# A change to a kernel

A Trainium2 kernel in raw Bass for eight cores. Each change is traced through the code before it is run; then its result is given, and at the end why.

## The inputs

From the reference program:

~~~python
kernel_name = 'mk_seq_preln_d1_jaxref_1024_e91f5b'
~~~

The reference program's inputs, by name, type and shape, before any split over the cores:

~~~text
L0_attn_x: float32 [8, 2048, 1024]
L0_attn_time_decay: float32 [1024]
L0_attn_time_first: float32 [1024]
L0_attn_time_mix_k: float32 [1, 1, 1024]
L0_attn_time_mix_v: float32 [1, 1, 1024]
L0_attn_time_mix_r: float32 [1, 1, 1024]
L0_attn_W_key: float32 [1024, 1024]
L0_attn_W_value: float32 [1024, 1024]
L0_attn_W_receptance: float32 [1024, 1024]
L0_attn_W_output: float32 [1024, 1024]
L0_ffn_router_w: float32 [1024, 16]
L0_ffn_router_bias: float32 [16]
L0_ffn_expert_gate_w: float32 [15, 1024, 512]
L0_ffn_expert_up_w: float32 [15, 1024, 512]
L0_ffn_expert_down_w: float32 [15, 512, 1024]
L0_ffn_conv_w: float32 [512, 1024, 3]
L0_ffn_shared_up_w: float32 [1024, 512]
L0_ffn_shared_down_w: float32 [512, 1024]
~~~

## The kernel

This version passes the check below. Parts that the changes do not touch are left out, as marked.

~~~python
import numpy as np
import concourse.bass as bass
import concourse.mybir as mybir
from concourse.bass_utils import run_bass_kernel_spmd
from contextlib import ExitStack
F32 = mybir.dt.float32
BF16 = mybir.dt.bfloat16
I32 = mybir.dt.int32
U32 = mybir.dt.uint32
AF = mybir.ActivationFunctionType
OP = mybir.AluOpType
AX = mybir.AxisListType
B, T, C = 8, 2048, 1024
CC = 8
NT = T // 128
NCH = 4
NU = NCH * CC
# ... lines 18 to 21 left out
CAP = 320
# ... lines 23 to 28 left out
S_LAST = NCH - 1
NW = 4
BUF = [0, 1, 0, 1, 0, 1, 0, 1, 0, 1, 2, 0, 3, 1, 2]
# ... lines 32 to 35 left out
class Done:
    def __init__(self, sem, ms, px):
        self.sem, self.ms, self.px, self.v = sem, ms, px, 0
    def __call__(self, inst, key=None):
        inst.then_inc(self.sem, 1)
# ... lines 41 to 43 left out
def stages():
# ... lines 45 to 52 left out
    for e in range(NE):
        for ic in range(ICC):
            out += [("g", (("E", e), ic)), ("u", (("E", e), ic))]
            if e == 0:
                out.append(("sd", 4 + ic))
            if ic == 1 and e in (4, 5):
                out += [("sd", 2 * e), ("sd", 2 * e + 1)]
            if ic == 1 and e in (8, 9):
                out += [("sd", 2 * e - 4), ("sd", 2 * e - 3)]
# ... lines 62 to 65 left out
        out.append(("dn", e))
    return out
def build_one(ms, rec):
    nc = bass.Bass("TRN2", target_bir_lowering=False)
    def MS(key):
        return 1 if rec else ms[key]
    def dram(name, shape, dt=F32, kind="ExternalInput"):
        return nc.dram_tensor(name, shape, dt, kind=kind)
    x_d = dram("x", [T, C])
    wqkv_d = dram("wqkv", [CC, 128, 3 * C])
    wo_d = dram("wo", [128, CC * C])
# ... lines 77 to 83 left out
    su_d = dram("su", [128, ICC * C])
    sd_d = dram("sd", [128, ICC * C])
    rw_d = dram("rw", [128, CC * 16])
    wb_d = dram("wb_d", [len(CASTED), 128, 3 * 4096], BF16, "Internal")
    ln2_d = dram("ln2_d", [T + CAP, C], BF16, "Internal")
    l2T_d = dram("l2T_d", [NCH, 128, CC * 528], BF16, "Internal")
    tab_d = dram("tab_d", [NTAB + 2 * T, 2], F32, "Internal")
    xg_d = dram("xg_d", [NS + 2 * T, C], BF16, "Internal")
    yr_d = dram("yr_d", [NS + T, C], F32, "Internal")
    out_d = dram("out", [T + CAP, C], F32, "ExternalOutput")
    BASE = 16512
    pos = [BASE]
    def place(name, shape, dt, off=None):
        n = int(np.prod(shape[1:])) * (2 if dt == BF16 else 4)
        if off is None:
            off = pos[0]
            pos[0] += -(-n // 32) * 32
        return nc.alloc_sbuf_tensor_at(name, shape, dt, offset=off), off
    wqkv, o_a = place("wqkv", [128, CC, 3, CC, 128], BF16)
    mix0, o_m0 = place("mix0", [128, 3, CC, 512], BF16)
    mix1, o_m1 = place("mix1", [128, 3, CC, 512], BF16)
    mix = [mix0, mix1]
    wo, o_b = place("wo_sb", [128, CC, C], BF16)
    lnT, o_lt = place("lnT", [128, CC, 528], BF16)
    ln2T, o_l2 = place("ln2T", [128, CC, 528], BF16)
    yT0, o_y0 = place("yT0", [128, CC, 512], BF16)
    yT1, o_y1 = place("yT1", [128, CC, 512], BF16)
    yT = [yT0, yT1]
    xr0, o_x = place("xr0", [128, C], F32)
    xr1, _ = place("xr1", [128, C], F32)
    xr = [xr0, xr1]
# ... lines 115 to 127 stand in the diff
    rwS, _ = place("rw_sb", [128, CC, 16], BF16)
    ewt, _ = place("ewt", [128, CC], F32)
    eut, _ = place("eut", [128, CC], F32)
    epst, _ = place("epst", [128, 1], F32)
    car, _ = place("car", [128, CC, 2], F32)
    st1 = [place(f"st1_{i}", [128, 8], F32)[0] for i in range(2)]
    st2 = [place(f"st2_{i}", [128, 8], F32)[0] for i in range(2)]
    bns = [place(f"bns{i}", [128, 2, 6], F32)[0] for i in range(2)]
    lg, _ = place("lg", [128, 4, 16], F32)
    m8, _ = place("m8", [128, 4, 8], F32)
    i8, _ = place("i8", [128, 4, 8], U32)
    oh, _ = place("oh", [128, 4, 2, 16], F32)
    ohr, _ = place("ohr", [128, 4, 2, 16], F32)
    ohb, _ = place("ohb", [128, 4, 16], BF16)
    dl, _ = place("dl", [128, 4, 20], F32)
    cnt, _ = place("cnt", [128, 16], F32)
    ssum, _ = place("ssum", [128, 4], F32)
    okt, _ = place("okt", [128, NT, 2], F32)
    kpt, _ = place("kpt", [128, NT, 2], F32)
    slt, _ = place("slt", [128, NT, 2], F32)
    ef, _ = place("ef", [128, NT, 2], F32)
    rk, _ = place("rk", [128, NT, 2], F32)
    tks, _ = place("tks", [128, NT, 2, 2], F32)
    rowi, _ = place("rowi", [128, NT, 2], I32)
    w15, _ = place("w15", [128, NT], F32)
    flg, _ = place("flg", [128, 1], F32)
    flg_i, _ = place("flg_i", [128, 1], I32)
    assert pos[0] <= 212863, pos[0]
    w_off = [o_m0, o_m1, o_a, o_a + 24576]
    wt = [place(f"wt{j}", [128, 3 * 4096], BF16, w_off[j])[0] for j in range(NW)]
    cwS = [place(f"cwS{ic}", [128, 24, 128], BF16, o_a + 6144 * ic)[0] for ic in range(ICC)]
    suS, _ = place("suS", [128, ICC, CC, 128], BF16, o_a + 24576)
    sdS, _ = place("sdS", [128, ICC, C], BF16, o_a + 24576 + 8192)
    xg = [place(f"xg{j}", [128, NTT, C], BF16, o_b + 6144 * j)[0] for j in range(2)]
    l2r = [place(f"l2r{j}", [128, C], BF16, o_b + 12288 + 2048 * j)[0] for j in range(2)]
    lnS = [place("lnS0", [128, CC, 528], BF16, o_lt)[0], place("lnS1", [128, CC, 528], BF16, o_x)[0]]
    hS = [place(f"hS{j}", [128, ICC, 512], BF16, o_y0 + 4096 * j)[0] for j in range(2)]
    hE = [place(f"hE{j}", [128, ICC, CAP], BF16, o_y1 + 2560 * j)[0] for j in range(2)]
    tabS, _ = place("tabS", [128, NCOL, 2], F32, o_y1 + 5120)
    idxS, _ = place("idxS", [128, NCOL], I32, o_y1 + 5632)
# ... lines 168 to 174 stand in the diff
    fbx = [place(f"fbx{j}", [128, C], F32, o_a + 4096 * j)[0] for j in range(3)]
    fidx, _ = place("fidx", [128, 2, NT], I32, o_a + 12288)
    fidx1, _ = place("fidx1", [128, NT], I32, o_a + 12416)
    fwm, _ = place("fwm", [128, NT, 2], F32, o_a + 12480)
    fz, _ = place("fz", [128, C], F32, o_a + 16384)
# ... lines 180 to 186 left out
    EYE = tri[:, 256:384]
    wraw = tks[:, :, :, 1]
    cur = lnT[:, :, 16:528]
    prev = lnT[:, :, 15:527]
    def lns(q):
# ... lines 192 to 197 stand in the diff
        return wt[BUF[e]][:, 8192:12288].rearrange("p (k o) -> p k o", k=ICC)
    plan = stages()
    gn = {}
    for what, a in plan:
        if what == "g":
            gn[a] = len(gn)
    with ExitStack() as st:
        sem = lambda n: st.enter_context(nc.semaphore(n))
        ps = st.enter_context(nc.psum_tensor("ps", [128, 8, 512], F32))
        pt = [ps[:, 6 + j, :].bitcast(BF16).rearrange("p (k t) -> p k t", k=CC) for j in range(2)]
        s_pe, s_dv, s_sc, s_pl = sem("s_pe"), sem("s_dv"), sem("s_sc"), sem("s_pl")
        s_par, s_cst, s_tri, s_rw, s_tk = sem("s_par"), sem("s_cst"), sem("s_tri"), sem("s_rw"), sem("s_tk")
        s_w = [sem(f"s_w{d}") for d in range(CC)]
# ... lines 211 to 220 stand in the diff
        s_ew = [[sem(f"s_ew{j}_{p}") for p in range(3)] for j in range(NW)]
        s_eb = [[sem(f"s_eb{j}_{p}") for p in range(3)] for j in range(NW)]
        s_ls = [sem(f"s_ls{i}") for i in range(2)]
        s_l2r = [sem(f"s_l2r{i}") for i in range(2)]
        s_t0, s_tb, s_tab, s_z = sem("s_t0"), sem("s_tb"), sem("s_tab"), sem("s_z")
        s_xg = [sem(f"s_xg{i}") for i in range(2)]
        s_acc = [sem(f"s_acc{i}") for i in range(NY)]
        s_fg, s_fs = sem("s_fg"), sem("s_fs")
        PE, DV, SC, PL = Done(s_pe, ms, "t"), Done(s_dv, ms, "v"), Done(s_sc, ms, "s"), Done(s_pl, ms, "p")
        def ytile(e, j):
            return e * NTT + j
        def w_here(eng, e, p):
            nth = len([f for f in range(e + 1) if BUF[f] == BUF[e] and (f in CASTED) == (e in CASTED)])
            eng.wait_ge((s_eb if e in CASTED else s_ew)[BUF[e]][p], 16 * nth)
# ... lines 235 to 241 stand in the diff
                    if BUF[e] == 3:
                        eng.wait_ge(s_pe, MS("t:sd15"))
            elif p < 2:
                eng.wait_ge(s_pe, MS(f"t:u{gn[(('E', f), 2 * p + 1)]}"))
            else:
                eng.wait_ge(s_pe, MS(f"t:d{ytile(f, NTT - 1)}_1"))
        def w_next(what, a):
            if what == "u" and a == (("S", S_LAST), ICC - 1):
                return [(BUF.index(2), p) for p in range(3)]
            if what == "sd" and a == NT - 1:
                return [(BUF.index(3), p) for p in range(3)]
            if what == "u" and a[0][0] == "E" and a[1] % 2 == 1:
                e, p = a[0][1], a[1] // 2
            elif what == "dn":
                e, p = a, 2
            else:
                return []
            return [(f, p) for f in range(e + 1, NE) if BUF[f] == BUF[e]][0:1]
        def acc_no(what, a):
            return acc_order.index((what, a))
        acc_order = []
        for what, a in plan:
            if what == "sd":
# ... lines 265 to 270 stand in the diff
            elif n >= 4:
                eng.wait_ge(s_pe, MS(f"t:u{gn[(('S', 1), ICC - 1)]}"))
        def acc_all(eng, n):
            for r in range(NY):
                k = (n - r + NY - 1) // NY
                if k > 0:
                    eng.wait_ge(s_acc[r], 16 * k)
        def acc_rows(eng, n):
            acc_all(eng, max([m + 1 for m in range(n) if acc_order[m][0] == "dn"], default=0))
# ... lines 280 to 282 left out
        def _(t):
            def unit(n):
                s, d, p = n // CC, n % CC, n % 2
                for b, key in enumerate(("k", "v", "r")):
# ... lines 287 to 290 left out
                    if b == 0 and n >= 1:
                        t.wait_ge(s_sc, MS(f"s:e{n - 1}"))
                    elif b == 1 and n >= 1:
                        t.wait_ge(s_dv, MS(f"v:ev{n - 1}"))
                    elif b == 2 and n >= 2:
                        t.wait_ge(s_dv, MS(f"v:y{n - 2}"))
                    bank = b if b < 2 else 2 + p
                    for kc in range(CC):
                        mm = t.matmul(ps[:, bank, :], wqkv[:, d, b, kc, :], mix[s % 2][:, b, kc, :],
                                      start=(kc == 0), stop=(kc == CC - 1))
                    PE(mm, f"{key}{n}")
            def turn1(g):
                t.wait_ge(s_sc, MS(f"s:ln1n{g}"))
# ... lines 304 to 310 left out
            def turn2(g):
                c, i = g // 4, g % 4
                t.wait_ge(s_sc, MS(f"s:ln2n{g}"))
                if g >= 1:
                    t.wait_ge(s_sc, MS(f"s:l2t{g - 1}"))
                for kc in range(CC):
                    mm = t.transpose(pt[1][:, kc, :], ln2tok[g % 2][:, 128 * kc:128 * (kc + 1)], EYE)
                PE(mm, f"T2_{g}")
            def wo_half(g, h):
# ... lines 320 to 324 left out
                if g >= 1:
                    t.wait_ge(s_dv, MS(f"v:x1_{g - 1}_{h}"))
                for kc in range(CC):
                    mm = t.matmul(ps[:, 4 + h, :], yT[c % 2][:, kc, 128 * i:128 * (i + 1)],
                                  wo[:, kc, 512 * h:512 * (h + 1)], start=(kc == 0), stop=(kc == CC - 1))
                PE(mm, f"wo{g}_{h}")
            def logits(c):
                if c == 0:
                    t.wait_ge(s_rw, 16)
                t.wait_ge(s_sc, MS(f"s:l2t{4 * c + 3}"))
# ... lines 335 to 349 left out
            def gate(a):
# ... lines 351 to 353 left out
                if n == 0:
                    t.wait_ge(s_sc, MS("s:e31"))
                elif n == 1:
                    t.wait_ge(s_dv, MS("v:y30"))
                else:
                    t.wait_ge(s_sc, MS(f"s:si{n - 2}"))
                if kind == "S":
                    if q == 0:
                        t.wait_ge(s_cw[ic], 16)
                    if ic == 0 and q < S_LAST:
                        t.wait_ge(s_ls[q % 2], 16 * (q // 2 + 1))
# ... lines 365 to 368 left out
                else:
                    if ic == 0:
                        last = ytile(q, NTT - 1)
                        t.wait_ge(s_sc, MS(f"s:xt{last - last % 2}"))
# ... lines 373 to 379 left out
            def up(a):
# ... lines 381 to 386 left out
                elif n == 1:
                    t.wait_ge(s_dv, MS("v:y31"))
# ... lines 389 to 398 left out
            def bank_read(h, what, a):
# ... lines 400 to 402 left out
                elif h == 0:
                    t.wait_ge(s_sc, MS(f"s:y{b}"))
                else:
                    t.wait_ge(s_dv, MS(f"v:yo{b}"))
            def shared_down(g):
# ... lines 408 to 414 left out
                t.wait_ge(s_dv, MS(f"v:h{gn[(('S', c), ICC - 1)]}"))
# ... lines 416 to 420 left out
            def turn_rows(e):
                t.wait_ge(s_xg[e % 2], 16 * NTT * (e // 2 + 1))
                for j, (o, w) in enumerate(TOKTILES):
                    q = ytile(e, j)
                    if q == 0:
                        t.wait_ge(s_dv, MS(f"v:rkf{S_LAST}"))
                    elif q == 1:
                        t.wait_ge(s_sc, MS("s:l2t15"))
                    elif q % 2 == 0:
                        t.wait_ge(s_sc, MS(f"s:xt{q - 2}"))
# ... lines 431 to 435 left out
            def down(e):
                w_here(t, e, 2)
                t.wait_ge(s_dv, MS(f"v:h{gn[(('E', e), ICC - 1)]}"))
# ... lines 439 to 466 left out
            for what, a in plan:
                if what == "g":
                    gate(a)
                elif what == "u":
                    up(a)
                elif what == "T2":
                    turn2(a)
                elif what == "wo":
                    wo_half(a, 0)
                    wo_half(a, 1)
                elif what == "lg":
                    logits(a)
                elif what == "rk":
                    ranks(a)
                elif what == "sd":
                    shared_down(a)
                elif what == "T":
                    turn_rows(a)
                elif what == "dn":
                    down(a)
        @blk.vector
        def _(v):
            def settle():
                v.wait_ge(s_dv, DV.v)
            def stats1(g):
# ... lines 492 to 495 left out
                if g >= 2:
                    v.wait_ge(s_sc, MS(f"s:ln1n{g - 2}"))
# ... lines 498 to 510 left out
            def mixmul(s, b):
                settle()
                for cc in range(CC):
                    DV(v.tensor_scalar(mix[s % 2][:, b, cc, :], mix[s % 2][:, 2, cc, :], TM(b, cc), None, OP.mult))
            def mixadd(s, b):
                settle()
                DV(v.tensor_tensor(mix[s % 2][:, b], mix[s % 2][:, b], prev, OP.add), f"x{'kvr'[b]}{s}")
            def y(n):
                s, d = n // CC, n % CC
# ... lines 520 to 531 stand in the diff
                    for i, h in WO_AT.get(e, []) if s >= 1 else []:
                        x1add(4 * (s - 1) + i, h)
                if n >= 2:
                    v.wait_ge(s_pl, MS(f"p:co{n - 2}"))
                DV(v.tensor_tensor_scan(PQ[p][:, 1, 1:513], decay, EV[p][:, 1, :], car[:, d, 1:2], OP.mult, OP.add), f"Q{n}")
                v.wait_ge(s_dv, MS(f"v:ev{n}"))
                DV(v.tensor_tensor_scan(PQ[p][:, 0, 1:513], decay, EV[p][:, 0, :], car[:, d, 0:1], OP.mult, OP.add), f"P{n}")
                if n >= 1:
                    y(n - 1)
# ... lines 541 to 557 stand in the diff
                    v.wait_ge(s_cst, 16)
                v.wait_ge(s_pe, MS(f"t:lg{c}"))
                DV(v.tensor_tensor(lg[:], ps[:, 6, 0:64].rearrange("p (a b) -> p a b", a=4),
                                   RB.unsqueeze(1).broadcast_to([128, 4, 16]), OP.add), f"lgev{c}")
                settle()
# ... lines 563 to 567 left out
                if c >= 1:
                    v.wait_ge(s_sc, MS(f"s:rex{c - 1}"))
# ... lines 570 to 578 left out
                DV(v.tensor_tensor(ohb[:], oh[:, :, 0, :], oh[:, :, 1, :], OP.add), f"oh{c}")
            def place_rows(c):
# ... lines 581 to 583 left out
                DV(v.tensor_tensor(lg[:], ps[:, 6, 0:64].rearrange("p (a b) -> p a b", a=4),
                                   cnt[:].unsqueeze(1).broadcast_to([128, 4, 16]), OP.add))
                settle()
                DV(v.tensor_tensor(cnt[:], cnt[:], ps[:, 6, 64:80], OP.add), f"rkf{c}")
                for i in range(2):
                    DV(v.tensor_tensor(ohr[:, :, i, :], oh[:, :, i, :], lg[:], OP.mult))
                v.wait_ge(s_sc, MS(f"s:rex{c}"))
                DV(v.tensor_reduce(ssum[:], dl[:, :, 0:16], AX.X, OP.add))
                v.wait_ge(s_dv, DV.v - 1)
                DV(v.tensor_reduce(rk[:, gs, :], ohr[:], AX.X, OP.add))
                v.wait_ge(s_dv, DV.v - 1)
                DV(v.scalar_tensor_tensor(ssum[:].unsqueeze(2), ssum[:].unsqueeze(2), 1e-6, dl[:, :, 16:17], OP.mult, OP.add))
                settle()
                DV(v.tensor_scalar(ssum[:], ssum[:], 1.0, None, OP.add))
# ... lines 598 to 603 left out
                DV(v.scalar_tensor_tensor(okt[:, gs, :], rk[:, gs, :], 255.5, okt[:, gs, :], OP.is_gt, OP.add))
                DV(v.scalar_tensor_tensor(slt[:, gs, :], rk[:, gs, :], float(NCOL // NTT), ef[:, gs, :], OP.mult, OP.add))
                DV(v.scalar_tensor_tensor(kpt[:, gs, :], ef[:, gs, :], NE - 0.5, kpt[:, gs, :], OP.is_lt, OP.mult))
                settle()
                DV(v.tensor_tensor(wraw[:, gs, 1:2], wraw[:, gs, 0:1], dl[:, :, 16:17], OP.mult), f"wr{c}")
                DV(v.tensor_scalar(okt[:, gs, :], okt[:, gs, :], float(1 - 128 * NCOL), None, OP.mult))
                settle()
                DV(v.scalar_tensor_tensor(slt[:, gs, :], slt[:, gs, :], float(NTT), okt[:, gs, :], OP.mult, OP.add))
                settle()
                DV(v.tensor_tensor(slt[:, gs, :], slt[:, gs, :], DUMP[:, gs, :], OP.subtract))
                DV(v.scalar_tensor_tensor(okt[:, gs, :], ef[:, gs, :], NE - 0.5, wraw[:, gs, :], OP.is_gt, OP.mult))
                settle()
                DV(v.tensor_tensor(slt[:, gs, :], slt[:, gs, :], kpt[:, gs, :], OP.mult))
                DV(v.tensor_tensor(w15[:, gs].unsqueeze(2), okt[:, gs, 0:1], okt[:, gs, 1:2], OP.add))
                settle()
                DV(v.tensor_tensor(rowi[:, gs, :], slt[:, gs, :], DUMP[:, gs, :], OP.add), f"rows{c}")
            def hmul(a):
                (kind, q), ic = a
                n = gn[a]
                v.wait_ge(s_sc, MS(f"s:si{n}"))
                v.wait_ge(s_pe, MS(f"t:u{n}"))
                pu = 2 * (n % 2) + 1
                if kind == "S":
                    if ic == 0:
                        v.wait_ge(s_pe, MS(f"t:sd{4 * (q - 2) + 3}" if q >= 2 else "t:wo11_1"))
# ... lines 629 to 633 left out
            def shared_out(g):
                n = acc_no("sd", g)
                v.wait_ge(s_pe, MS(f"t:sd{g}"))
# ... lines 637 to 655 left out
            DV(v.memset(ln2tok[0][:], 0.0), "zero")
            DV(v.memset(lnT[:, :, 15:16], 0.0))
            DV(v.memset(ln2T[:, :, 0:16], 0.0), "halo")
            DV(v.memset(car[:], 0.0))
            for i in range(2):
                DV(v.memset(PQ[i][:, :, 0:1], 0.0))
# ... lines 662 to 671 left out
            v.wait_ge(s_sc, MS("s:eu"))
            for s in range(NCH):
                for d in range(CC):
# ... lines 675 to 679 left out
                    if s < S_LAST:
# ... lines 681 to 696 left out
            for what, a in plan:
                if what == "u":
                    hmul(a)
                elif what == "wo":
                    x1add(a, 0)
                    x1add(a, 1)
                elif what == "lg":
                    top2(a)
                elif what == "rk":
                    place_rows(a)
                    if a == S_LAST:
# ... lines 708 to 710 left out
                        DV(v.tensor_copy(flg_i[:], flg[:]), "flag")
                elif what == "sd":
                    shared_out(a)
                elif what == "idx":
                    v.wait_ge(s_tab, 16)
# ... lines 716 to 723 stand in the diff
                elif what == "dn":
                    yout(a)
        @blk.scalar
        def _(s_):
            def ln_stats(src, scr, junk):
                SC(s_.activation(junk, src, AF.Copy, accum_out=scr[:, 0:1]))
                s_.wait_ge(s_sc, SC.v)
                SC(s_.activation(scr[:, 1:2], scr[:, 0:1], AF.Copy, scale=-1.0 / C))
                s_.wait_ge(s_sc, SC.v)
                SC(s_.activation(junk, src, AF.Square, bias=scr[:, 1:2], accum_out=scr[:, 2:3]))
                s_.wait_ge(s_sc, SC.v)
                SC(s_.activation(scr[:, 3:4], scr[:, 2:3], AF.Ln, scale=1.0 / C, bias=epst[:]))
                s_.wait_ge(s_sc, SC.v)
                SC(s_.activation(scr[:, 4:5], scr[:, 3:4], AF.Exp, scale=-0.5))
                s_.wait_ge(s_sc, SC.v)
                SC(s_.activation(scr[:, 5:6], scr[:, 1:2], AF.Copy, scale=scr[:, 4:5]))
            def first1(g):
                scr = st1[g % 2]
                s_.wait_ge(s_dv, MS(f"v:st{g}"))
                SC(s_.activation(scr[:, 3:4], scr[:, 7:8], AF.Ln, bias=epst[:]))
                SC(s_.activation(scr[:, 1:2], scr[:, 6:7], AF.Copy, scale=-1.0))
                s_.wait_ge(s_sc, SC.v - 1)
                SC(s_.activation(scr[:, 4:5], scr[:, 3:4], AF.Exp, scale=-0.5))
                s_.wait_ge(s_sc, SC.v)
                SC(s_.activation(scr[:, 5:6], scr[:, 1:2], AF.Copy, scale=scr[:, 4:5]))
            def stat1(g):
                s_.wait_ge(s_x[g % 2], 16 * ((g - 4) // 2 + 2))
                s_.wait_ge(s_pe, MS(f"t:T1_{g - 1}"))
                ln_stats(xr[g % 2][:], st1[g % 2], ln1tok[:])
            def norm1(g):
                s_.wait_ge(s_sc, SC.v)
                if g >= 1:
                    s_.wait_ge(s_pe, MS(f"t:T1_{g - 1}"))
                SC(s_.activation(ln1tok[:], xsrc(g)[:], AF.Identity, scale=st1[g % 2][:, 4:5], bias=st1[g % 2][:, 5:6]),
                   f"ln1n{g}")
            def stat2(g):
                s_.wait_ge(s_dv, MS(f"v:x1_{g}_1"))
                if g == 0:
                    s_.wait_ge(s_z, 16 * NTT)
# ... lines 763 to 777 stand in the diff
                if g == 0:
                    s_.wait_ge(s_dv, MS("v:halo"))
                s_.wait_ge(s_pe, MS(f"t:T2_{g}"))
                SC(s_.activation(ln2T[:, :, 16 + 128 * i:144 + 128 * i], pt[1], AF.Copy), f"l2t{g}")
# ... lines 782 to 793 stand in the diff
                s_.wait_ge(s_pe, MS(f"t:r{n}"))
                SC(s_.activation(ps[:, 2 + n % 2, :], ps[:, 2 + n % 2, :], AF.Exp, scale=-1.0), f"E{n}")
            def rec_(n):
                s_.wait_ge(s_dv, MS(f"v:D{n}"))
                SC(s_.activation(ps[:, 2 + n % 2, :], ps[:, 2 + n % 2, :], AF.Ln))
                s_.wait_ge(s_sc, SC.v)
                SC(s_.activation(ps[:, 2 + n % 2, :], ps[:, 2 + n % 2, :], AF.Exp, scale=-1.0), f"rec{n}")
            def rex(c):
                s_.wait_ge(s_dv, MS(f"v:dl{c}"))
                SC(s_.activation(dl[:, :, 0:17], dl[:, :, 0:17], AF.Exp), f"rex{c}")
# ... lines 804 to 810 stand in the diff
                w = 512 if a[0][0] == "S" else CAP
                SC(s_.activation(sg[n % 2][:, 0:w], ps[:, 2 * (n % 2), 0:w], AF.Silu), f"si{n}")
            def land_rows(e):
                for j, (o, w) in enumerate(TOKTILES):
                    q = ytile(e, j)
                    if q % 2 == 0:
                        s_.wait_ge(s_pe, MS(f"t:T{q}"))
                        SC(s_.activation(xgT[e % 2][:, :, o:o + w], pt[0][:, :, 0:w], AF.Copy), f"xt{q}")
            def yout(e):
                for j, (o, w) in enumerate(TOKTILES):
                    q = ytile(e, j)
                    n = acc_no("dn", q)
                    s_.wait_ge(s_pe, MS(f"t:d{q}_0"))
                    ring_free(s_, n)
                    SC(s_.activation(ysb[n % NY][0:w, 0:512], ps[0:w, 4, :], AF.Copy, scale=tabS[0:w, q, 1:2]), f"y{q}")
            s_.wait_ge(s_dv, MS("v:eps"))
            for g in range(4):
                first1(g)
                norm1(g)
            s_.wait_ge(s_par, 16)
            SC(s_.activation(ewt[:], par[:, 8:16], AF.Exp))
# ... lines 832 to 844 stand in the diff
                        land2(b + d - 6)
                    if s >= 2 and d == 0:
# ... lines 847 to 868 stand in the diff
                        stat1(a + 4)
                        norm1(a + 4)
            land2(10)
            for what, a in plan:
                if what == "g":
# ... lines 874 to 881 stand in the diff
                    st_ln2(a)
                elif what == "lg":
# ... lines 884 to 891 stand in the diff
                elif what == "dn":
                    yout(a)
        @blk.gpsimd
        def _(g_):
            pieces = [(k, p) for k in range(len(CASTED)) for p in range(3)]
            def to_bf16(m):
                k, p = pieces[m]
                g_.dma_start(wb_d[k][:, 4096 * p:4096 * (p + 1)], ew_d[CASTED[k]][:, 4096 * p:4096 * (p + 1)]
                             ).then_inc(s_wb[k], 16)
            def carry(n):
                d, p = n % CC, n % 2
                g_.wait_ge(s_dv, MS(f"v:dn{n}"))
                PL(g_.tensor_copy(car[:, d, :].unsqueeze(2), PQ[p][:, :, 512:513]), f"co{n}")
                if CC <= n + 2 < NU:
                    g_.wait_ge(s_pl, MS(f"p:co{n + 2 - CC}"))
                    PL(g_.tensor_copy(PQ[p][:, :, 0:1], car[:, (n + 2) % CC, :].unsqueeze(2)), f"ci{n + 2}")
            def table(c):
                g_.wait_ge(s_dv, MS(f"v:rows{c}"))
                if c == 0:
                    g_.wait_ge(s_t0, 16)
                for g in range(4 * c, 4 * c + 4):
                    for k in range(2):
                        g_.indirect_dma_start(tab_d[:], bass.IndirectOffsetOnAxis(ap=rowi[:, g, k:k + 1], axis=0),
                                              tks[:, g, k, :], None).then_inc(s_tb, 16)
            def expert_w(e, p):
                if e in CASTED:
                    return
                w_free(g_, e, p)
                g_.dma_start(wt[BUF[e]][:, 4096 * p:4096 * (p + 1)], ew_d[e][:, 4096 * p:4096 * (p + 1)]
                             ).then_inc(s_ew[BUF[e]][p], 16)
            def rows_in(e):
                if e == 0:
                    g_.wait_ge(s_dv, MS("v:idx"))
                    g_.wait_ge(s_pe, MS("t:wo15_1"))
                    for i in range(2):
                        g_.wait_ge(s_l2s[i], 16 * 8)
                if e >= 2:
                    g_.wait_ge(s_pe, MS(f"t:T{ytile(e - 2, NTT - 1)}"))
                for j, (o, w) in enumerate(TOKTILES):
                    q = ytile(e, j)
                    g_.indirect_dma_start(xg[e % 2][0:w, j, :], None, ln2_d[:],
                                          bass.IndirectOffsetOnAxis(ap=idxS[0:w, q:q + 1], axis=0)
                                          ).then_inc(s_xg[e % 2], 16)
# ... lines 935 to 942 stand in the diff
            def rows_add(e):
                acc_all(g_, acc_no("dn", ytile(e, 0)))
                for j, (o, w) in enumerate(TOKTILES):
                    q = ytile(e, j)
                    n = acc_no("dn", q)
                    g_.wait_ge(s_sc, MS(f"s:y{q}"))
                    g_.wait_ge(s_dv, MS(f"v:yo{q}"))
                    g_.indirect_dma_start(out_d[:], bass.IndirectOffsetOnAxis(ap=idxS[0:w, q:q + 1], axis=0),
                                          ysb[n % NY][0:w, :], None, compute_op=OP.add).then_inc(s_acc[n % NY], 16)
            g_.dma_start(tri[:], tri_d[:]).then_inc(s_tri, 16)
            for i in range(2):
                g_.wait_ge(s_x[i], 16)
                g_.wait_ge(s_x0[i], 16)
            for d in range(3):
                g_.dma_start(wqkv[:, d].rearrange("p b k o -> p (b k o)"), wqkv_d[d]).then_inc(s_w[d], 16)
            g_.dma_start(rwS[:].rearrange("p k o -> p (k o)"), rw_d[:]).then_inc(s_rw, 16)
            m = 0
            for n in range(NU):
                s, d = n // CC, n % CC
                if n + 3 < CC:
                    g_.wait_ge(s_pe, MS(f"t:k{n}"))
                    g_.dma_start(wqkv[:, n + 3].rearrange("p b k o -> p (b k o)"), wqkv_d[n + 3]).then_inc(s_w[n + 3], 16)
                if n == 5:
                    g_.dma_start(wo[:].rearrange("p k o -> p (k o)"), wo_d[:]).then_inc(s_wo, 16)
                if n in CAST_UNITS:
# ... lines 968 to 975 stand in the diff
                if n == 30:
                    g_.wait_ge(s_pe, MS("t:r29"))
                    g_.dma_start(suS[:].rearrange("p i k o -> p (i k o)"), su_d[:]).then_inc(s_su, 16)
                if n < NU - CC:
                    carry(n)
                elif n < NU - 2:
# ... lines 982 to 984 left out
            g_.wait_ge(s_pe, MS("t:r30"))
            g_.dma_start(sdS[:].rearrange("p k o -> p (k o)"), sd_d[:]).then_inc(s_sd, 16)
            for p in range(3):
                expert_w(1, p)
            for what, a in plan:
                if what == "rk":
                    table(a)
                elif what == "sd":
                    shared_add(a)
# ... lines 994 to 999 stand in the diff
                elif what == "dn":
                    rows_add(a)
                elif what == "u" and a[0][0] == "S" and m < len(pieces):
# ... lines 1003 to 1010 stand in the diff
            def ld_x(g):
                if g in (2, 3):
                    sy.dma_start(x1r[g - 2][:], x_d[128 * g:128 * (g + 1), :]).then_inc(s_x0[g - 2], 16)
                    return
                if g >= 4:
# ... lines 1016 to 1032 stand in the diff
                    sy.wait_ge(s_sc, MS("s:ln1n15"))
# ... lines 1034 to 1040 stand in the diff
                else:
                    sy.wait_ge(s_pe, MS("t:wo15_1"))
                sy.dma_start(l2r[g % 2][:], ln2_d[128 * g:128 * (g + 1), :]).then_inc(s_l2r[g % 2], 16)
            def expert_w(e, p):
                if e not in CASTED:
                    return
                sy.wait_ge(s_wb[CASTED.index(e)], 16 * 3)
                w_free(sy, e, p)
                sy.dma_start(wt[BUF[e]][:, 4096 * p:4096 * (p + 1)],
                             wb_d[CASTED.index(e)][:, 4096 * p:4096 * (p + 1)]).then_inc(s_eb[BUF[e]][p], 16)
            for g in range(4):
                ld_x(g)
            sy.dma_start(par[:], par_d[:]).then_inc(s_par, 16)
            sy.dma_start(cst[:], cst_d[:]).then_inc(s_cst, 16)
            sy.dma_start(tks[:].rearrange("p a b c -> p (a b c)"), tk_d[:]).then_inc(s_tk, 16)
            sy.dma_start(tab_d[0:NTAB, :].rearrange("(p a) c -> p (a c)", p=128),
                         tab0_d.rearrange("(p a) c -> p (a c)", p=128)).then_inc(s_t0, 16)
            ld_x(4)
            ld_x(5)
            sy.wait_ge(s_dv, MS("v:zero"))
            for o, w in TOKTILES:
                sy.dma_start(ln2_d[T + o:T + o + w, :], ln2tok[0][0:w, :]).then_inc(s_z, 16)
            for s in range(NCH):
# ... lines 1064 to 1099 stand in the diff
                if what == "sd" and a + 2 < NT:
                    ld_l2r(a + 2)
                elif what == "idx":
                    sy.wait_ge(s_tb, 16 * 2 * NT)
                    sy.wait_ge(s_pe, MS("t:wo15_1"))
                    sy.dma_start(tabS[:].rearrange("p a c -> p (a c)"),
                                 tab_d[0:NTAB, :].rearrange("(p a) c -> p (a c)", p=128)).then_inc(s_tab, 16)
                for e, p in w_next(what, a):
                    expert_w(e, p)
        main.close()
        def landed(eng, s_dma, n):
            eng.wait_ge(s_dma, 16 * n)
            if s_dma is s_fg:
                eng.dma_reset(range(s_dma.num, s_dma.num + 1))
            eng.sem_clear(s_dma)
            nc.all_engine_barrier()
        def slots(v, gs, settle):
# ... lines 1117 to 1120 left out
            v.scalar_tensor_tensor(okt[:, gs, :], rk[:, gs, :], -0.5, okt[:, gs, :], OP.is_gt, OP.mult)
            v.tensor_scalar(kpt[:, gs, :], ef[:, gs, :], NE - 0.5, None, OP.is_gt)
            v.scalar_tensor_tensor(slt[:, gs, :], ef[:, gs, :], float(CAP), rk[:, gs, :], OP.mult, OP.add)
            settle()
            v.tensor_tensor(slt[:, gs, :], slt[:, gs, :], tokb, OP.subtract)
            v.scalar_tensor_tensor(okt[:, gs, :], kpt[:, gs, :], 0.5, okt[:, gs, :], OP.is_lt, OP.mult)
            settle()
            v.tensor_tensor(slt[:, gs, :], slt[:, gs, :], okt[:, gs, :], OP.mult)
            v.tensor_tensor(fwm[:, gs, :], wraw[:, gs, :], okt[:, gs, :], OP.mult)
            settle()
            v.tensor_tensor(fidx[:, :, gs].rearrange("p c t -> p t c"), slt[:, gs, :], tokb, OP.add)
            v.scalar_tensor_tensor(kpt[:, gs, 1:2], okt[:, gs, 1:2], float(-T), slt[:, gs, 1:2], OP.mult, OP.add)
            settle()
            v.scalar_tensor_tensor(fidx1[:, gs].unsqueeze(2), kpt[:, gs, 1:2], float(T), tokb[:, :, 1:2], OP.add, OP.add)
        everyone = slice(0, NT)
        most = nc.values_load(flg_i[0:1, 0:1])
        with nc.If(most > CAP):
# ... lines 1138 to 1147 left out
            with nc.Fori(0, PASSES - 1):
                nc.all_engine_barrier()
                nc.vector.tensor_scalar(rk[:], rk[:], float(-CAP), None, OP.add)
# ... lines 1151 to 1192 left out
                for g in range(NT):
                    rows = slice(128 * g, 128 * (g + 1))
                    nc.gpsimd.dma_start(fbx[0][:], out_d[rows, :]).then_inc(s_fg, 16)
# ... lines 1196 to 1204 left out
                    nc.sync.dma_start(out_d[rows, :], fbx[0][:]).then_inc(s_fs, 16)
# ... lines 1206 to 1256 left out
~~~

## The check

Each version is built for the chip and then run in the instruction-level simulator with its race detector on. The run must end, and the outputs must be finite and agree with the reference within bounds. A version can fail by a data race, a semaphore race, a deadlock, NaN or inf, wrong values, a read of memory that it has not written, or a refusal by the build. The simulator fills memory that was never written with NaN and refuses most reads of bytes that still belong to an earlier tile.

## Change 1, to the kernel above

~~~diff
--- before.py
+++ after.py
@@ -115,13 +115,13 @@
     ln1tok, _ = place("ln1tok", [128, C], BF16)
     x1r0, o_x1 = place("x1r0", [128, C], F32)
     x1r1, _ = place("x1r1", [128, C], F32)
-    x1r = [x1r0, x1r1]
     ln2tok = [place(f"ln2tok{i}", [128, C], BF16)[0] for i in range(2)]
     PQ0, o_t = place("PQ0", [128, 2, 516], F32)
     PQ1, _ = place("PQ1", [128, 2, 516], F32)
     PQ = [PQ0, PQ1]
     EV = [place(f"EV{i}", [128, 2, 512], F32)[0] for i in range(2)]
-    DN, _ = place("DN", [128, 2, 512], F32)
+    x1r2, o_sg = place("x1r2", [128, C], F32)
+    x1r = [x1r0, x1r1, x1r2]
     par, _ = place("par_sb", [128, 40], F32)
     cst, _ = place("cst_sb", [128, 80], F32)
     tri, _ = place("tri_sb", [128, 384], BF16)
@@ -168,7 +168,8 @@
     xgT = [place(f"xgT{j}", [128, CC, CAP], BF16, o_x1 + 5120 * j)[0] for j in range(2)]
     ysb = [place(f"ysb{j}", [128, C], F32, o_t + 4096 * j)[0] for j in range(4)]
     ysb += [place(f"ysb{4 + j}", [128, C], F32, o_x + 4096 * j)[0] for j in range(2)]
-    sg = [place(f"sg{j}", [128, 512], F32, o_t + 16384 + 2048 * j)[0] for j in range(2)]
+    sg = [place(f"sg{j}", [128, 512], F32, o_sg + 2048 * j)[0] for j in range(2)]
+    x1m = [place(f"x1m{j}", [128, C], F32, o_m0 + 8192 + 4096 * j)[0] for j in range(4)]
     fbs, _ = place("fbs", [128, CAP], F32, o_m1)
     fby = [place(f"fby{j}", [128, C], F32, o_m1 + 2048 + 4096 * j)[0] for j in range(3)]
     fbl, _ = place("fbl", [128, C], BF16, o_m1 + 14336)
@@ -192,6 +193,8 @@
         return ln2T if q == S_LAST else lnS[q % 2]
     def xsrc(g):
         return x1r[g - 2] if g in (2, 3) else xr[g % 2]
+    def x1t(g):
+        return x1m[g - 12] if g >= 12 else x1r[(g + 1) % 3]
     def w_gu(e, ic, j):
         return wt[BUF[e]][:, (2 * ic + j) * C:(2 * ic + j + 1) * C].rearrange("p (k o) -> p k o", k=CC)
     def w_dn(e):
@@ -211,10 +214,12 @@
         s_wo = sem("s_wo")
         s_x = [sem(f"s_x{i}") for i in range(2)]
         s_x0 = [sem(f"s_x0{i}") for i in range(2)]
-        s_x1l = [sem(f"s_x1l{i}") for i in range(2)]
-        s_x1s = [sem(f"s_x1s{i}") for i in range(2)]
+        s_x1l = [sem(f"s_x1l{i}") for i in range(3)]
+        s_x1s = [sem(f"s_x1s{i}") for i in range(3)]
+        s_x1ml = [sem(f"s_x1ml{i}") for i in range(4)]
+        s_x1ms = sem("s_x1ms")
         s_l2s = [sem(f"s_l2s{i}") for i in range(2)]
-        s_l2T = sem("s_l2T")
+        s_l2T = [sem(f"s_l2T{i}") for i in range(NCH - 1)]
         s_cw = [sem(f"s_cw{i}") for i in range(ICC)]
         s_su, s_sd = sem("s_su"), sem("s_sd")
         s_wb = [sem(f"s_wb{i}") for i in range(len(CASTED))]
@@ -235,7 +240,10 @@
         def w_free(eng, e, p):
             f = max([f for f in range(e) if BUF[f] == BUF[e]], default=None)
             if f is None:
-                if BUF[e] < 2:
+                if BUF[e] == 0 and p > 0:
+                    eng.wait_ge(s_sc, MS("s:ln2n15"))
+                    eng.wait_ge(s_x1ms, 16 * 4)
+                elif BUF[e] < 2:
                     eng.wait_ge(s_pe, MS("t:r23" if BUF[e] == 0 else "t:r31"))
                 else:
                     eng.wait_ge(s_pe, MS(f"t:u{gn[(('S', S_LAST), ICC - 1)]}"))
@@ -265,6 +273,17 @@
                 acc_order.append(("sd", a))
             if what == "dn":
                 acc_order += [("dn", ytile(a, j)) for j in range(NTT)]
+        def x1_here(eng, g):
+            if g >= 12:
+                eng.wait_ge(s_x1ml[g - 12], 16)
+            else:
+                eng.wait_ge(s_x1l[(g + 1) % 3], 16 * ((g + 1) // 3 + ((g + 1) % 3 > 0)))
+        def x1_stored(eng, g):
+            eng.wait_ge(s_x1s[(g + 1) % 3], 16 * ((g + 1) // 3 + ((g + 1) % 3 > 0)))
+        def x1_all(eng):
+            for g in (9, 10, 11):
+                x1_stored(eng, g)
+            eng.wait_ge(s_x1ms, 16 * 4)
         def ring_free(eng, n):
             if n >= NY:
                 eng.wait_ge(s_acc[n % NY], 16 * (n // NY))
@@ -520,12 +539,14 @@
                 if d == 0 and s >= 2:
                     v.wait_ge(s_pe, MS(f"t:wo{4 * (s - 2) + 3}_1"))
                 v.wait_ge(s_sc, MS(f"s:rec{n}"))
-                DV(v.tensor_tensor(yT[s % 2][:, d, :], DN[:, 0, :], ps[:, 2 + n % 2, :], OP.mult), f"y{n}")
+                DV(v.tensor_tensor(yT[s % 2][:, d, :], EV[n % 2][:, 0, :], ps[:, 2 + n % 2, :], OP.mult), f"y{n}")
             def wkv(n):
                 d, p = n % CC, n % 2
                 decay = ewt[:, d:d + 1].broadcast_to([128, 512])
                 v.wait_ge(s_sc, MS(f"s:e{n}"))
                 v.wait_ge(s_pe, MS(f"t:v{n}"))
+                if n >= 2:
+                    v.wait_ge(s_dv, MS(f"v:y{n - 2}"))
                 DV(v.tensor_tensor(EV[p][:, 0, :], EV[p][:, 1, :], ps[:, 1, :], OP.mult), f"ev{n}")
                 if n > CC:
                     s, e = (n - 1) // CC, (n - 1) % CC
@@ -541,17 +562,15 @@
                 v.wait_ge(s_dv, MS(f"v:P{n}"))
                 if n >= CC:
                     v.wait_ge(s_pl, MS(f"p:ci{n}"))
-                if n >= 1:
-                    v.wait_ge(s_dv, MS(f"v:y{n - 1}"))
-                DV(v.scalar_tensor_tensor(DN[:], EV[p][:], eut[:, d:d + 1], PQ[p][:, :, 0:512], OP.mult, OP.add), f"dn{n}")
+                DV(v.scalar_tensor_tensor(EV[p][:], EV[p][:], eut[:, d:d + 1], PQ[p][:, :, 0:512], OP.mult, OP.add), f"dn{n}")
                 v.wait_ge(s_sc, MS(f"s:E{n}"))
                 v.wait_ge(s_dv, MS(f"v:dn{n}"))
-                DV(v.scalar_tensor_tensor(ps[:, 2 + p, :], ps[:, 2 + p, :], 1.0, DN[:, 1, :], OP.add, OP.mult), f"D{n}")
+                DV(v.scalar_tensor_tensor(ps[:, 2 + p, :], ps[:, 2 + p, :], 1.0, EV[p][:, 1, :], OP.add, OP.mult), f"D{n}")
             def x1add(g, h):
                 half = slice(512 * h, 512 * (h + 1))
                 v.wait_ge(s_pe, MS(f"t:wo{g}_{h}"))
-                v.wait_ge(s_x1l[g % 2], 16 * (g // 2 + 1))
-                DV(v.tensor_tensor(x1r[g % 2][:, half], x1r[g % 2][:, half], ps[:, 4 + h, :], OP.add), f"x1_{g}_{h}")
+                x1_here(v, g)
+                DV(v.tensor_tensor(x1t(g)[:, half], x1t(g)[:, half], ps[:, 4 + h, :], OP.add), f"x1_{g}_{h}")
             def top2(c):
                 gs = slice(4 * c, 4 * c + 4)
                 if c == 0:
@@ -716,8 +735,8 @@
                     DV(v.tensor_copy(idxS[:], tabS[:, :, 0]), "idx")
                 elif what == "T":
                     if a == 0:
+                        x1_all(v)
                         for i in range(2):
-                            v.wait_ge(s_x1s[i], 16 * 8)
                             v.wait_ge(s_l2s[i], 16 * 8)
                         v.wait_ge(s_pe, MS("t:T2_15"))
                     land_rows(a)
@@ -763,15 +782,15 @@
                 if g >= 2:
                     s_.wait_ge(s_pe, MS(f"t:T2_{g - 2}"))
                     s_.wait_ge(s_l2s[g % 2], 16 * (g // 2))
-                ln_stats(x1r[g % 2][:], st2[g % 2], ln2tok[g % 2][:])
+                ln_stats(x1t(g)[:], st2[g % 2], ln2tok[g % 2][:])
             def norm2(g):
                 s_.wait_ge(s_sc, SC.v)
-                SC(s_.activation(ln2tok[g % 2][:], x1r[g % 2][:], AF.Identity, scale=st2[g % 2][:, 4:5],
+                SC(s_.activation(ln2tok[g % 2][:], x1t(g)[:], AF.Identity, scale=st2[g % 2][:, 4:5],
                                  bias=st2[g % 2][:, 5:6]), f"ln2n{g}")
             def land2(g):
                 c, i = g // 4, g % 4
                 if i == 0 and c >= 1:
-                    s_.wait_ge(s_l2T, 16 * c)
+                    s_.wait_ge(s_l2T[c - 1], 16 * 4)
                     s_.wait_ge(s_pe, MS(f"t:lg{c - 1}"))
                     s_.wait_ge(s_sc, SC.v)
                     SC(s_.activation(ln2T[:, :, 14:16], ln2T[:, :, 526:528], AF.Copy))
@@ -782,12 +801,9 @@
             def st_ln2(g):
                 s_.wait_ge(s_sc, MS(f"s:ln2n{g}"))
                 s_.dma_start(ln2_d[128 * g:128 * (g + 1), :], ln2tok[g % 2][:]).then_inc(s_l2s[g % 2], 16)
-            def st_l2T(c):
-                s_.wait_ge(s_sc, MS(f"s:l2t{4 * c + 3}"))
-                s_.dma_start(l2T_d[c], ln2T[:].rearrange("p k t -> p (k t)")).then_inc(s_l2T, 16)
             def ex_k(n):
                 if n >= 2:
-                    s_.wait_ge(s_dv, MS(f"v:dn{n - 2}"))
+                    s_.wait_ge(s_dv, MS(f"v:D{n - 2}"))
                 s_.wait_ge(s_pe, MS(f"t:k{n}"))
                 SC(s_.activation(EV[n % 2][:, 1, :], ps[:, 0, :], AF.Exp), f"e{n}")
             def ex_r(n):
@@ -804,7 +820,7 @@
             def silu(a):
                 n = gn[a]
                 if n == 0:
-                    s_.wait_ge(s_dv, MS("v:y31"))
+                    x1_stored(s_, 10)
                 s_.wait_ge(s_pe, MS(f"t:g{n}"))
                 if n >= 2:
                     s_.wait_ge(s_dv, MS(f"v:h{n - 2}"))
@@ -832,13 +848,13 @@
             s_.wait_ge(s_sc, SC.v)
             SC(s_.activation(ewt[:], ewt[:], AF.Exp, scale=-1.0))
             SC(s_.activation(eut[:], par[:, 0:8], AF.Exp), "eu")
+            ex_k(0)
             stat1(4)
             norm1(4)
             for s in range(NCH):
                 for d in range(CC):
                     n = CC * s + d
                     a, b = 4 * (s + 1), 4 * (s - 1)
-                    ex_k(n)
                     if s >= 2 and d == 6:
                         rex(s - 2)
                     if s >= 1 and d in (6, 7):
@@ -847,22 +863,21 @@
                         land2(b - 2)
                     if s >= 2 and d == 3:
                         land2(b - 1)
+                    ex_r(n)
+                    if n + 1 < NU:
+                        ex_k(n + 1)
                     if s >= 2 and d == 1:
                         norm2(b - 1)
                         st_ln2(b - 1)
                     if s < S_LAST and d <= 2:
                         stat1(a + 1 + d)
-                    ex_r(n)
-                    if s < S_LAST and d <= 2:
                         norm1(a + 1 + d)
                     if s >= 1 and 4 <= d <= 6:
                         stat2(b + d - 4)
+                        norm2(b + d - 4)
                     rec_(n)
                     if s >= 1 and 4 <= d <= 6:
-                        norm2(b + d - 4)
                         st_ln2(b + d - 4)
-                    if s >= 2 and d == 4:
-                        st_l2T(s - 2)
                     if s >= 2 and d == 0:
                         stat2(b - 1)
                     if s + 2 < NCH and d == 7:
@@ -874,8 +889,6 @@
                     silu(a)
                 elif what == "T2":
                     land2(a)
-                    if a == 11:
-                        st_l2T(2)
                 elif what == "ln2":
                     stat2(a)
                     norm2(a)
@@ -884,8 +897,8 @@
                     rex(a)
                 elif what == "T":
                     if a == 0:
+                        x1_all(s_)
                         for i in range(2):
-                            s_.wait_ge(s_x1s[i], 16 * 8)
                             s_.wait_ge(s_l2s[i], 16 * 8)
                         s_.wait_ge(s_pe, MS("t:T2_15"))
                     land_rows(a)
@@ -935,8 +948,7 @@
             def shared_add(g):
                 n = acc_no("sd", g)
                 if g == 0:
-                    for i in range(2):
-                        g_.wait_ge(s_x1s[i], 16 * 8)
+                    x1_all(g_)
                 acc_rows(g_, n)
                 g_.wait_ge(s_dv, MS(f"v:so{g}"))
                 g_.dma_start(out_d[128 * g:128 * (g + 1), :], ysb[n % NY][:], accum_op=OP.add).then_inc(s_acc[n % NY], 16)
@@ -968,8 +980,7 @@
                     to_bf16(m)
                     m += 1
                 if n == 24:
-                    for p in range(3):
-                        expert_w(0, p)
+                    expert_w(0, 0)
                 if 25 <= n <= 28:
                     g_.wait_ge(s_pe, MS(f"t:r{n - 1}"))
                     g_.dma_start(cwS[n - 25][:].rearrange("p k o -> p (k o)"), cw_d[n - 25]).then_inc(s_cw[n - 25], 16)
@@ -994,6 +1005,8 @@
                 elif what == "idx":
                     rows_in(0)
                     rows_in(1)
+                    expert_w(0, 1)
+                    expert_w(0, 2)
                 elif what == "T":
                     if a + 2 < NE:
                         rows_in(a + 2)
@@ -1003,8 +1016,12 @@
                     g_.wait_ge(s_pe, MS(f"t:u{gn[a]}"))
                     to_bf16(m)
                     m += 1
-                for e, p in w_next(what, a):
-                    expert_w(e, p)
+                if what == "dn":
+                    for e, p in w_next("u", (("E", a), 1)) + w_next("u", (("E", a), 3)) + w_next("dn", a):
+                        expert_w(e, p)
+                elif what == "sd" or (what == "u" and a[0][0] == "S"):
+                    for e, p in w_next(what, a):
+                        expert_w(e, p)
             acc_all(g_, len(acc_order))
         @blk.sync
         def _(sy):
@@ -1016,17 +1033,28 @@
                     sy.wait_ge(s_sc, MS(f"s:ln1n{g - 2 if g >= 6 else g - 4}"))
                 sy.dma_start(xr[g % 2][:], x_d[128 * g:128 * (g + 1), :]).then_inc(s_x[g % 2], 16)
             def ld_x1(g):
-                if g < 2:
-                    sy.wait_ge(s_sc, MS(f"s:ln1n{g + 2}"))
-                else:
-                    sy.wait_ge(s_x1s[g % 2], 16 * (g // 2))
-                    sy.wait_ge(s_sc, MS(f"s:ln2n{g - 2}"))
-                sy.dma_start(x1r[g % 2][:], x_d[128 * g:128 * (g + 1), :]).then_inc(s_x1l[g % 2], 16)
+                if g >= 12:
+                    sy.wait_ge(s_pe, MS("t:r23"))
+                    sy.dma_start(x1t(g)[:], x_d[128 * g:128 * (g + 1), :]).then_inc(s_x1ml[g - 12], 16)
+                    return
+                if g >= 3:
+                    x1_stored(sy, g - 3)
+                    sy.wait_ge(s_sc, MS(f"s:ln2n{g - 3}"))
+                elif g != 1:
+                    sy.wait_ge(s_sc, MS("s:ln1n3"))
+                sy.dma_start(x1t(g)[:], x_d[128 * g:128 * (g + 1), :]).then_inc(s_x1l[(g + 1) % 3], 16)
             def st_x1(g):
                 sy.wait_ge(s_dv, MS(f"v:x1_{g}_1"))
-                sy.dma_start(out_d[128 * g:128 * (g + 1), :], x1r[g % 2][:]).then_inc(s_x1s[g % 2], 16)
+                sy.dma_start(out_d[128 * g:128 * (g + 1), :], x1t(g)[:]).then_inc(
+                    s_x1ms if g >= 12 else s_x1s[(g + 1) % 3], 16)
+            def st_l2T(g):
+                c, o = g // 4, 16 + 128 * (g % 4)
+                h = 2 if g % 4 == 0 else 0
+                sy.wait_ge(s_sc, MS(f"s:l2t{g}"))
+                sy.dma_start(l2T_d[c].rearrange("p (k t) -> p k t", k=CC)[:, :, o - h:o + 128],
+                             ln2T[:, :, o - h:o + 128]).then_inc(s_l2T[c], 16)
             def ld_ls(q):
-                sy.wait_ge(s_l2T, 16 * (q + 1))
+                sy.wait_ge(s_l2T[q], 16 * 4)
                 if q == 0:
                     sy.wait_ge(s_dv, MS("v:xr3"))
                 elif q == 1:
@@ -1034,7 +1062,8 @@
                     sy.wait_ge(s_pe, MS("t:T1_15"))
                 else:
                     sy.wait_ge(s_pe, MS(f"t:u{gn[(('S', q - 2), ICC - 1)]}"))
-                sy.dma_start(lnS[q % 2][:].rearrange("p k t -> p (k t)"), l2T_d[q]).then_inc(s_ls[q % 2], 16)
+                sy.dma_start(lnS[q % 2][:, :, 14:528], l2T_d[q].rearrange("p (k t) -> p k t", k=CC)[:, :, 14:528]
+                             ).then_inc(s_ls[q % 2], 16)
             def ld_l2r(g):
                 if g >= 2:
                     sy.wait_ge(s_dv, MS(f"v:so{g - 2}"))
@@ -1064,36 +1093,44 @@
                 a, b = 4 * (s + 1), 4 * (s - 1)
                 if s < S_LAST:
                     ld_x(a + 2)
-                if s == 1:
-                    ld_x1(b)
                 if s >= 2:
                     st_x1(b - 1)
+                    st_l2T(b - 2)
                 if s < S_LAST:
                     ld_x(a + 3)
                 if s >= 1:
                     ld_x1(b + 1)
                 if s + 2 < NCH:
                     ld_x(a + 4)
+                if s >= 1:
+                    ld_x1(b + 2)
+                if s + 2 < NCH:
                     ld_x(a + 5)
+                if s == 0:
+                    ld_x1(0)
+                if s >= 2:
+                    st_l2T(b - 1)
                 if s == S_LAST:
+                    for g in range(12, 16):
+                        ld_x1(g)
                     ld_ls(0)
                 if s >= 1:
                     st_x1(b)
-                    ld_x1(b + 2)
+                    ld_x1(b + 3)
                     st_x1(b + 1)
-                    ld_x1(b + 3)
+                    st_l2T(b)
                     st_x1(b + 2)
+                    st_l2T(b + 1)
                     if s < S_LAST:
                         ld_x1(b + 4)
             ld_ls(1)
-            ld_x1(12)
             st_x1(11)
-            ld_x1(13)
-            for g in range(12, 16):
+            st_l2T(10)
+            st_x1(12)
+            st_l2T(11)
+            ld_ls(2)
+            for g in range(13, 16):
                 st_x1(g)
-                if g < 14:
-                    ld_x1(g + 2)
-            ld_ls(2)
             ld_l2r(0)
             ld_l2r(1)
             for what, a in plan:
~~~

### Trace

1. The hunks in order.
- `DN` goes; `x1r2` takes its place, and `x1r` becomes three slots.
- `sg` moves to `o_sg`; `x1m` is four tiles inside `mix0`.
- `x1t(g)` picks slot `(g + 1) % 3`, or `x1m[g - 12]`.
- Semaphores: `s_x1l`, `s_x1s` become three; `s_x1ml`, `s_x1ms` are new; `s_l2T` becomes one per chunk.
- `w_free` has a new arm for expert 0, pieces 1 and 2; helpers `x1_here`, `x1_stored`, `x1_all` appear.
- Vector: `dn` works in place in `EV`; `D` and `y` read `EV`; `ev` waits `y{n-2}`; `x1add` uses the new slots.
- Scalar: `ex_k` waits `D{n-2}` and runs one unit ahead; norms move; `st_l2T` leaves; `silu` waits a store.
- Gpsimd: expert 0's pieces 1 and 2 move to `idx`; later refills move to `dn`.
- Sync: `ld_x1`, `st_x1`, quarter-chunk `st_l2T`, narrower `ld_ls`, new order.

2. Layout. `DN` was 2·512·4 = 4096 bytes and `x1r2` is 1024·4 = 4096, so the total is unchanged. From `o_t`, two `PQ` take 8256 bytes and two `EV` 8192, so `o_sg` is `o_t + 16448`. `ysb0..3` end at `o_t + 16384`, and `sg` takes exactly 4096 bytes from `o_sg`. `mix0` is 24576 bytes; `x1m` covers 8192 to 24576, which is pieces 1 and 2 of `wt[0]`. Piece 0 covers 0 to 8192 and is disjoint.

3. Does merging `DN` into `EV` lose a value? Both scans read `EV` before `dn`, which waits `P{n}`; that count includes Q. `dn` writes each element where it reads it. `D{n}` waits `dn{n}`. `y{n}` waits `rec{n}`, which waits `D{n}`. Next writers: `e{n+2}` overwrites half 1 after `v:D{n}`, and `ev{n+2}` overwrites half 0 after `v:y{n}`. `y(n)` is issued in `wkv(n+1)`, ahead of that wait. Both halves are covered.

4. Slot counts. Slot 1 holds g = 0, 3, 6, 9; slot 2 holds 1, 4, 7, 10; slot 0 holds 2, 5, 8, 11. `x1_here` gives 16 for g=0, 1 and 2; 32 for g=3 (4//3 + 1) and g=5 (6//3); 64 for 9, 10 and 11. A reload at g waits store g-3 and `ln2n{g-3}`; the stored tile already waited `x1_{g-3}_1`. Loads 0 and 2 wait `ln1n3`, the last use of those slots for x chunks 2 and 3. Load 1 goes to fresh `x1r2`. No two loads or stores of one slot are in flight together, so the Trainium skill's DMA page warning about a shared semaphore does not bite there.

5. `s_x1ms` and each `s_l2T[c]` do have several DMAs in flight. Is a partial count ever waited on? Every wait is `16 * 4`, the full sum of four DMAs, and a full sum cannot be met early.

6. `x1m` lifetime. Loads wait `t:r23`, the last matmul reading `mix0` (s=2). DV adds after `s_x1ml`; scalar reads after `x1_g_1`; sync stores. Then pieces 1 and 2 of expert 0 wait `s:ln2n15` and `s_x1ms >= 64`, which cover the readers and, through them, the add. `expert_w(0, 0)` still waits `r23`.

7. `sg` over `x1r2`: `silu` at n=0 waits `x1_stored(10)`, count 64, the slot's last store. `norm2(10)` is settled by `st_ln2`'s wait on `ln2n10`. The old `y31` wait guarded `DN`, which is gone; `EV` does not meet `sg`.

8. Quarter stores of `ln2T`. For g=4c the slice is 14:144, the others 128 columns, together 14:528. The halo 14:16 is written by scalar ahead of `l2t{4c}`, or by `halo`, which `land2(0)` waits for. Overwriting starts in `land2(4c)` after `s_l2T[c-1] >= 64`. `ld_ls` reads back only 14:528. Are columns 0:14 ever read? The body of `lns` readers is left out; `land2` refreshes only 14:16, and `cwS` has 24 = 3·8 blocks, which matches three taps from column 14. The printed lines show no wider reader.

9. Sync order, hand run. s=1: loads 10, 11, `ld_x1(1)`, 12, `ld_x1(2)`, 13, store 0, `ld_x1(3)` (needs `ln2n0`, d=4), store 1, `st_l2T(0)` (l2t0, d=6), store 2, `st_l2T(1)` (d=7), `ld_x1(4)`. s=2: load 14 needs `ln1n12` (s=1, d=7); store 3 needs x1_3, which `stat2(3)` awaits at d=0; `st_l2T(2)` needs l2t2, landed early at s=2; load 15 needs `ln1n13` (d=0); `ld_x1(6)` needs `ln2n3` (d=1); `st_l2T(3)` needs l2t3 (d=3). `land2(4)` at d=6 then finds 64. s=3 runs the same way, and `r23` is past. None of these waits for an item behind it.

10. Tail: `st_x1(11)`, `st_l2T(10)`, `st_x1(12)`, `st_l2T(11)`, `ld_ls(2)`, stores 13 to 15. `ld_ls(2)` waits `u` of (S,0). Could that need store 13? Groups 12 to 15 have separate tiles, so no later add waits for a store. `land2(12)` needs `st_l2T(11)`, behind x1_12, which precedes T2_12 in any case. This closes.

11. Scalar runs `ex_k(n+1)` before `rec_(n)` and the norms. It waits `D{n-1}`, whose E was issued a unit earlier, and `k{n+1}`. PE reaches `k{n+1}` after `v{n}` (`ev{n-1}`) and `r{n}` (`y{n-2}`, from `rec{n-2}`), and `k{n+1}` itself waits `e{n}`. The unit chain has no cycle.

12. Could a transpose sit on PE between `r{n}` and `k{n+1}` and need a norm now behind `ex_k(n+1)`? PE's unit loop is left out. The landing points help: ln2 groups normalised at d=4, 5, 6 and next d=1 land at d=6, 7, 0 and 3, a lag of two units, so T2 has room after `k{n+1}`. T1 of the group normalised at d=0 or 1 is awaited by `stat1` at d+1, after `ex_k` of the unit beyond, so a T1 issued right after unit d+1 works. A T1 placed ahead of unit d+1 would cycle; the printed lines do not show one. `ex_k(0)` before `stat1(4)` has the same condition on T1_4.

13. Gpsimd refills. At `dn` for a, `rows_add(a)` waits on results of `down(a)`, then the refill waits `u` and `d` of the same a, all earlier on PE. The user is expert a+2 or later (8→11, 9→13, 10→14), so PE cannot wait on something behind itself. The first fills for buffers 2 and 3 still come from the `u` and `sd` calls. Expert 0's pieces 1 and 2 are issued at `idx`, before its gates, and count 16 as `w_here` wants. `s_ew` stays separate from `s_eb`.

14. Final readers of the stored rows: `x1_all` waits stores 9, 10, 11 (64 each) and `s_x1ms` 64, before `shared_add` accumulates into `out_d` and before `xgT` overwrites the x1 slots.

15. Weighing. The riskiest new access is `x1m` in the memory of `wt[0]`, closed by `eng.wait_ge(s_x1ms, 16 * 4)` with `s:ln2n15`. The remaining doubt is the scalar lookahead against the unprinted PE placement of T1, which would show as a deadlock. With no fault on the printed lines, the forecast is a pass.

Verdict before the run: it passes the check (chance of passing: 82 in 100).

### Result

The version passed the check.

## Why change 1 passed

A near version produced NaN or inf:

~~~text
NonfiniteError: l2T_d has 14336 nan elements, 2.6515151515151514%
~~~

From that version to this one:

~~~diff
--- before.py
+++ after.py
@@ -1063,5 +1063,6 @@
                 else:
                     sy.wait_ge(s_pe, MS(f"t:u{gn[(('S', q - 2), ICC - 1)]}"))
-                sy.dma_start(lnS[q % 2][:].rearrange("p k t -> p (k t)"), l2T_d[q]).then_inc(s_ls[q % 2], 16)
+                sy.dma_start(lnS[q % 2][:, :, 14:528], l2T_d[q].rearrange("p (k t) -> p k t", k=CC)[:, :, 14:528]
+                             ).then_inc(s_ls[q % 2], 16)
             def ld_l2r(g):
                 if g >= 2:
~~~

The easiest place to break is the hand-over through `l2T_d`. The store is now four slices per chunk, 14:144 and then three of 128 columns, so 14:528 is written and columns 0:14 of each 528-column row never are. In the kernel before the change, the whole tile `ln2T[:]` was stored, and those columns held the zeros of the `"halo"` memset.

The line that keeps it right is the narrowed load, `lnS[q % 2][:, :, 14:528]` from `[:, :, 14:528]` of `l2T_d[q]`, behind `s_l2T[q] >= 64`: it reads exactly what was stored.

The near version differs only there: it loads all of `l2T_d[q]`. The message counts 14336 NaN elements, which is 128·8·14, and 2.6515 % is 14 of 528, so the source read is one chunk of 128·8·528 = 540672 elements. The message does not say which chunk; likely the first, `ld_ls(0)`.

The deciding rule comes from the check: memory never written holds NaN, and the message reports NaN in the tensor that this DMA reads. The passing run shows that the matmuls do not need columns 0:14. What the near version would do on a chip was not run.

The trace in hindsight. The forecast was right. Step 8 decided it: the quarters cover 14:528 and the load "reads back only 14:528". It did not spell out that a full-chunk load would meet NaN. Steps 8 and 12 rested on left-out lines: the matmuls that read `lns(q)` (its own body, `return ln2T if q == S_LAST else lnS[q % 2]`, stands in the diff), and the PE unit loop that places T1 and T2. The pass settles in the simulator that no reader needs columns 0:14, and that running `ex_k(n + 1)` early does not deadlock.

To carry over. When a store to a DRAM scratch tensor is split into slices that leave out part of each row, compare the union of the slices with every load of that tensor; here 14:528 had to match on both sides.
